# A change to a kernel

A Trainium2 kernel in raw Bass. Each change is traced through the code before it is run; then its result is given, and at the end why.

## The inputs

The reference program's inputs, by name, type and shape:

~~~text
x: float32 [3125, 128]
src: int32 [100000]
dst: int32 [100000]
edge_attr_4: float32 [100000, 4]
edge_type_16: int32 [100000]
edge_weight: float32 [100000]
L0_gnn_msg_W1: float32 [256, 128]
L0_gnn_msg_b1: float32 [128]
L0_gnn_msg_W2: float32 [128, 128]
L0_gnn_msg_b2: float32 [128]
L0_gnn_upd_W1: float32 [256, 128]
L0_gnn_upd_b1: float32 [128]
L0_gnn_upd_W2: float32 [128, 128]
L0_gnn_upd_b2: float32 [128]
L0_gnn_att_W1: float32 [256, 128]
L0_gnn_att_b1: float32 [128]
L0_gnn_att_W2: float32 [128, 1]
L0_gnn_att_b2: float32 [1]
L0_gnn_glb_W: float32 [128, 128]
L0_gnn_glb_b: float32 [128]
L1_gnn_W1: float32 [128, 128]
L1_gnn_W2: float32 [128, 128]
L1_gnn_w_ih: float32 [384, 256]
L1_gnn_w_hh: float32 [384, 128]
L1_gnn_b_ih: float32 [384]
L1_gnn_b_hh: float32 [384]
L2_gnn_W_edge: float32 [4, 128, 128]
L2_gnn_b_edge: float32 [4, 128]
L2_gnn_W_ih: float32 [384, 128]
L2_gnn_W_hh: float32 [384, 128]
L2_gnn_b_ih: float32 [384]
L2_gnn_b_hh: float32 [384]
L3_gnn_bases: float32 [8, 128, 128]
L3_gnn_coefficients: float32 [16, 8]
L3_gnn_self_loop: float32 [128, 128]
~~~

## The kernel

This version passes the check below. Parts that the changes do not touch are left out, as marked.

~~~python
import numpy as np
import concourse.bass as bass
from concourse import mybir
from concourse.alu_op_type import AluOpType as ALU
from contextlib import ExitStack
F32, I32, BF16, F16 = mybir.dt.float32, mybir.dt.int32, mybir.dt.bfloat16, mybir.dt.float16
ACT = mybir.ActivationFunctionType
AX = mybir.AxisListType
P = 128
N = 3125
E = 100000
D = 128
NW = -(-N // P)
NP = NW * P
TAIL = N - (NW - 1) * P
EP = 125
EC = E // EP
QUAD = 4
NQ = 4
NQ0 = 6
ROUND = 48
NT = -(-((E + NW * (P - 1)) // P) // ROUND) * ROUND
NQUADS = -(-((E + NW * (P - 1)) // P) // QUAD)
NTP = NT + QUAD * NQ0
T4, T16 = 4, 16
# ... lines 26 to 31 stand in the diff
COPIES = 16
J = 36
SLOT = 2 * P
WORDS = 5
BINS = NW * NW
STRIPS = NW * T4
ROWS = STRIPS * P
DVE_TILES, ACT_TILES = (NT * share // 100 // COPIES * COPIES for share in (31, 40))
class Count:
    def __init__(self, eng, sem, start=0):
        self.eng, self.sem, self.n = eng, sem, start
    def step(self, ins):
        self.n = self.n + 1
        ins.then_inc(self.sem, 1)
        self.eng.wait_ge(self.sem, self.n)
class Program:
    def __init__(self, nc, ctx):
        self.nc, self.ctx = nc, ctx
        self.sems, self.used = {}, {}
    def sb(self, name, shape, dt=F32, ctx=None):
        self.used[name] = self.used.get(name, 0) + 1
        unique = name if self.used[name] == 1 else f"{name}_{self.used[name]}"
        return (ctx or self.ctx).enter_context(self.nc.sbuf_tensor(unique, shape, dt))
    def sem(self, name):
        if name not in self.sems:
            self.sems[name] = self.ctx.enter_context(self.nc.semaphore(name))
        return self.sems[name]
    def flag(self, eng):
        return eng.value_load(self.in_order[0:1, 0:1], min_val=0, max_val=1)
    def uid(self):
        self.used["uid"] = self.used.get("uid", 0) + 1
        return self.used["uid"]
    def end_phase(self):
        numbers = [s.num for s in self.sems.values()]
        every = range(min(numbers), max(numbers) + 1)
        self.nc.gpsimd.dma_reset(every)
        self.nc.all_engine_barrier()
        self.nc.sync.sem_clear(every)
        self.nc.all_engine_barrier()
def constants(k):
    nc = k.nc
    k.ident = k.sb("ident", [P, P])
    k.before = k.sb("before", [P, P])
    k.upto = k.sb("upto", [P, P])
    k.ones = k.sb("ones", [P, BANK])
    k.zeros = k.sb("zeros", [P, BANK])
    k.head = k.sb("head", [P, P])
    k.lane = k.sb("lane", [P, 1])
    k.tile_no = k.sb("tile_no", [P, NT])
    k.ps = k.ctx.enter_context(nc.psum_tensor("ps", [P, 8, BANK], F32))
    s_set, s_sel = k.sem("s_set"), k.sem("s_sel")
    with nc.Block() as block:
        @block.gpsimd
        def _(eng):
            eng.memset(k.ident[:, :], 0.0).then_inc(s_set, 1)
            eng.memset(k.before[:, :], 1.0).then_inc(s_set, 1)
            eng.memset(k.upto[:, :], 1.0).then_inc(s_set, 1)
            eng.memset(k.head[:, :], 1.0).then_inc(s_set, 1)
            eng.memset(k.ones[:, :], 1.0).then_inc(s_set, 1)
            eng.memset(k.zeros[:, :], 0.0).then_inc(s_set, 1)
            eng.iota(k.tile_no[:, :], [[1, NT]], 0, 0, allow_small_or_imprecise_dtypes=True).then_inc(s_set, 1)
            eng.iota(k.lane[:, :], [[0, 1]], 0, 1, allow_small_or_imprecise_dtypes=True).then_inc(s_set, 1)
            eng.wait_ge(s_set, 8)
            eng.affine_select(out=k.ident[:, :], in_=k.ident[:, :], compare_op=ALU.not_equal, fill=1.0,
                              base=0, pattern=[[-1, P]], channel_multiplier=1).then_inc(s_sel, 1)
            eng.affine_select(out=k.before[:, :], in_=k.before[:, :], compare_op=ALU.is_ge, fill=0.0,
                              base=-1, pattern=[[1, P]], channel_multiplier=-1).then_inc(s_sel, 1)
            eng.affine_select(out=k.upto[:, :], in_=k.upto[:, :], compare_op=ALU.is_ge, fill=0.0,
                              base=0, pattern=[[1, P]], channel_multiplier=-1).then_inc(s_sel, 1)
            eng.affine_select(out=k.head[:, :], in_=k.head[:, :], compare_op=ALU.is_ge, fill=0.0,
                              base=NW - 2, pattern=[[0, P]], channel_multiplier=-1).then_inc(s_sel, 1)
            eng.wait_ge(s_sel, 4)
    k.end_phase()
def route(k, a):
    nc = k.nc
    k.x, k.h, k.hT = k.sb("x", [P, NW, D]), k.sb("h", [P, NW, D]), k.sb("hT", [P, NP])
    k.by_dst = k.sb("by_dst", [P, NTP, D_WORDS])
    k.where = k.sb("where", [1, NTP // QUAD, 2 * QUAD], I32)
    k.loc_rows = nc.dram_tensor("loc_rows", [NB * P, P], BF16, kind="Internal").ap()
    k.first_node = k.sb("first_node", [P, NT])
# ... lines 112 to 115 left out
    with own:
# ... lines 117 to 145 left out
        after = k.sb("after", [EP, EC], I32, early)
# ... lines 147 to 151 left out
        ps = k.ps
# ... lines 153 to 159 left out
        def window_totals(eng, c):
            start = c.n
            with eng.Fori(0, NW) as w:
                c.n = w + start
                c.step(eng.tensor_scalar(eq[:, :], win[:, :], k.tile_no[0:EP, bass.ds(w, 1)], 0.0, ALU.is_equal,
# ... lines 165 to 178 left out
        def window_starts(eng, c):
# ... lines 180 to 216 left out
            c.step(eng.tensor_scalar(past[:, :], k.tile_no[:, :], col[:, 0:1], None, ALU.is_ge))
# ... lines 218 to 220 left out
            for h in range(2):
# ... lines 222 to 224 left out
                c.step(eng.tensor_scalar(to[:, :, QUAD:2 * QUAD], w, float(COL), None, ALU.add))
# ... lines 226 to 240 left out
        def places(eng, c):
            c.step(eng.memset(place[:, :], -1.0))
            start = c.n
            with eng.Fori(0, NW) as w:
                c.n = w * 4 + start
                c.step(eng.tensor_scalar(eq[:, :], win[:, :], k.tile_no[0:EP, bass.ds(w, 1)], None, ALU.is_equal))
# ... lines 247 to 257 left out
        with nc.Block() as block:
# ... lines 259 to 287 left out
            def _(eng):
# ... lines 289 to 314 left out
                for h in range(2):
                    half = slice(h * NT // 2, (h + 1) * NT // 2)
                    c.step(eng.tensor_tensor(shift[0:1, half], k.tile_no[0:1, half], ps[0:1, SHIFT + h, 0:NT // 2], ALU.subtract))
# ... lines 318 to 327 left out
        with nc.Block() as block:
            def copy_tiles(eng, first, last):
                eng.wait_ge(s_raw, 16)
                regs = [eng.alloc_register(f"tile_{k.uid()}") for _ in range(COPIES)]
                with eng.Fori(first // COPIES, last // COPIES) as i:
                    eng.load(regs, tile_of[0:1, bass.ds(i * COPIES, COPIES)])
                    for j, r in enumerate(regs):
                        tile = eng.snap(r, min_val=0, max_val=LT)
                        to, of = k.by_dst[:, bass.ds(i * COPIES + j, 1), :], by_tile[:, bass.ds(tile, 1), :]
                        if eng is nc.scalar:
                            eng.activation(to, of, ACT.Copy)
# ... lines 339 to 359 left out
            def _(eng):
                ordered = k.flag(eng)
                def stage(chunk, h):
                    at = chunk * SC
                    eng.activation(stage_i[:, h, :], dest[:, bass.ds(at, SC)], ACT.Copy).then_inc(s_staged, 1)
                    eng.activation(stage_w[:, h, :, :], pay[:, bass.ds(at, SC), :], ACT.Copy).then_inc(s_staged, 1)
# ... lines 366 to 448 left out
def every(numbers, n):
    return numbers[:, :].rearrange("p (r two) -> p r two", two=2).unsqueeze(1).to_broadcast([P, n, numbers.shape[1] // 2, 2])
def sort_bins(k, own, binned):
# ... lines 452 to 483 left out
    with nc.Block() as block:
# ... lines 485 to 496 left out
        def _(eng):
# ... lines 498 to 509 left out
            def scan(w):
# ... lines 511 to 515 left out
                eng.tensor_tensor(hot[:, w % 3, :, :], own_bin[:, :].unsqueeze(1).to_broadcast([P, NW, J]), window[:, :, :],
# ... lines 517 to 523 left out
                eng.tensor_tensor(word[:, w % 2, :, :, :], hot[:, w % 3, :, :].unsqueeze(1).to_broadcast([P, WORDS, NW, J]),
                                  words[:, :, bass.ds(first, J)].unsqueeze(2).to_broadcast([P, WORDS, NW, J]),
# ... lines 526 to 529 left out
            for w in range(NW):
# ... lines 531 to 533 left out
                q = k.psf[:, (w % 2) * 2 * BANK:(w % 2) * 2 * BANK + F]
                d.step(eng.tensor_tensor(picked[:, :, :].rearrange("p s j -> p (s j)"), q, flat(hot, w % 3), ALU.mult))
                d.step(eng.tensor_reduce(rank[:, :], picked[:, :, :].rearrange("p s j -> p j s"), AX.X, ALU.add))
                d.step(eng.tensor_copy(rank16[:, :, :], rank[:, :].unsqueeze(2).to_broadcast([P, J, 2])))
                for ch in range(CHUNKS):
# ... lines 539 to 541 left out
                    eng.tensor_tensor(in_pairs(place[:, n % 3, :, :]), every(slot_no, CH),
                                      rank16[:, ch * CH:(ch + 1) * CH, :].unsqueeze(2).to_broadcast([P, CH, SLOT // 2, 2]),
# ... lines 544 to 552 left out
        def _(eng):
            def count(w):
# ... lines 555 to 558 left out
                at = (w % 2) * 2 * BANK
                for a, b in ((0, BANK), (BANK, F)):
                    eng.matmul(k.psf[:, at + a:at + b], all_one[:, :], flat(run, w % 2)[:, a:b], start=True, stop=False)
                    last = eng.matmul(k.psf[:, at + a:at + b], lower[:, :], flat(hot, w % 3)[:, a:b], start=False, stop=True)
# ... lines 563 to 593 left out
        def _(eng):
            def store(w):
                eng.wait_ge(s_tr, w + 1)
                for half in range(2):
                    last = eng.activation(binned[:, :, :, w, half],
                                          k.ps[:, TURN + w % 2, half * P:half * P + M].rearrange("p (a s) -> p a s", a=WORDS),
                                          ACT.Copy)
                last.then_inc(s_bin, 1)
            for w in range(NW):
# ... lines 603 to 605 left out
                eng.activation(turned[:, w % 2, :], k.ps[0:M, PERM + w % 2, 0:SLOT], ACT.Copy).then_inc(s_out, 1)
# ... lines 607 to 610 left out
def decode(k, own, binned, src_of, dst_of, pair_of, part_of):
# ... lines 612 to 614 left out
    both = lambda t: flat(t).unsqueeze(2).to_broadcast([P, BINS * 2, 2])
# ... lines 616 to 633 left out
def build_blocks(k, own, src_of, dst_of, pair_of, part_of):
# ... lines 635 to 637 left out
    S = 2 * G
# ... lines 639 to 653 left out
    psf = k.psf
    with nc.Block() as block:
# ... lines 656 to 660 left out
        def _(eng):
            eng.wait_ge(s_set, 2)
            for g in range(GROUPS):
# ... lines 664 to 667 left out
                of = lambda t, n: t[:, at:at + S, :].unsqueeze(2).to_broadcast([P, S, n // 2, 2])
# ... lines 669 to 676 left out
        def _(eng):
            def turn(g):
# ... lines 679 to 681 left out
                for i in range(G):
                    last = eng.transpose(psf[:, BACK * BANK + i * P:BACK * BANK + (i + 1) * P],
                                         ahead[:, g % PIECES, i * P:(i + 1) * P], k.ident[:, :])
                last.then_inc(s_back, 1)
            for g in range(GROUPS):
# ... lines 687 to 699 left out
                for i in range(G):
                    for half in range(2):
                        e = 2 * i + half
                        for j in range(3):
                            last = eng.matmul(psf[:, AHEAD * BANK + i * P:AHEAD * BANK + (i + 1) * P], heavy[:, b, j, e, :],
# ... lines 705 to 712 left out
        def _(eng):
            def put_back(g):
# ... lines 715 to 717 left out
                eng.activation(back[:, g % PIECES, :], psf[:, BACK * BANK:BACK * BANK + G * P], ACT.Copy).then_inc(s_bev, 1)
            for g in range(GROUPS):
# ... lines 720 to 723 left out
                for i in range(G):
                    n = g * G + i
                    eng.wait_ge(s_mm, n + 1)
                    eng.activation(piece[:, g % PIECES, :, i * P:(i + 1) * P],
                                   k.ps[:, n % CNT, :].rearrange("p (t c) -> p t c", t=T4), ACT.Copy).then_inc(s_ev, 1)
                eng.wait_ge(s_ahead, g + 1)
                eng.activation(ahead[:, g % PIECES, :], psf[:, AHEAD * BANK:AHEAD * BANK + G * P], ACT.Copy).then_inc(s_aev, 1)
# ... lines 731 to 734 left out
        def _(eng):
            for half in range(2):
                eng.dma_start(k.more[half * P:(half + 1) * P, :].rearrange("p (n c) -> p n c", n=8),
                              k.zeros[:, 0:NP // 8].unsqueeze(1).to_broadcast([P, 8, NP // 8])).then_inc(s_more, 16)
# ... lines 739 to 760 left out
def build_any(k, own):
# ... lines 762 to 791 left out
    s_strip, s_low, s_split, s_slot, s_line, s_high, s_mark = (k.sem(x) for x in names)
# ... lines 793 to 797 left out
    with nc.Block() as block:
        @block.sync
        def _(eng):
            fits = eng.value_load(k.fits[0:1, 0:1], min_val=0, max_val=1)
            with eng.If(fits < 1):
# ... lines 803 to 810 left out
                for rows_of, col_of in ((lists[0], keys[0]), (lists[1], keys[1]), (pair_list, pair_keys[0]), (weights, by_tile)):
                    column = col_of[:, :, D_W] if col_of is by_tile else col_of[:, :]
# ... lines 813 to 841 left out
        def _(eng):
            fits = eng.value_load(k.fits[0:1, 0:1], min_val=0, max_val=1)
            with eng.If(fits < 1):
# ... lines 845 to 871 left out
                with eng.Fori(0, LT) as i:
# ... lines 873 to 884 left out
                    def twins(key, which, value):
                        c.step(eng.tensor_scalar(same[:, :], others[:, which, :], col(key), None, ALU.is_equal))
                        c.step(eng.scalar_tensor_tensor(twin[:, :], others[:, 1, :], col(keys[1]), same[:, :], ALU.is_equal,
                                                        ALU.mult, accum_out=total[:, :] if value is None else behind[:, :]))
                        if value is not None:
# ... lines 890 to 926 left out
                c.step(eng.tensor_scalar(rows[:, :], k.tile_no[:, 0:STRIPS], float(P), k.lane[:, 0:1], ALU.mult, ALU.add))
# ... lines 928 to 974 left out
def dense_pass(k, own, we, be, more):
    nc = k.nc
    RING, TABLES, PARTS, TAB = 8, 2, 3, NB
    last_b, last_c, wide = NB - 1, (NB - 1) * BANK, NP - (NB - 1) * BANK
# ... lines 979 to 985 left out
    with nc.Block() as block:
# ... lines 987 to 1003 left out
        def _(eng):
            for s in range(NW):
# ... lines 1006 to 1009 left out
                eng.activation(part[:, s % TABLES, 0, :], row, ACT.Copy).then_inc(s_high, 1)
                eng.wait_ge(s_dve, s + 1)
                eng.activation(part[:, s % TABLES, 1, :], row, ACT.Copy).then_inc(s_mid, 1)
            eng.wait_ge(s_pads, 1)
            eng.activation(pads[:, 0:wide], k.ps[:, last_b, 0:wide], ACT.Copy).then_inc(s_turned, 1)
            eng.wait_ge(s_tr, 1)
            eng.activation(turned[:, :], k.ps[:, TAB, 0:P], ACT.Copy).then_inc(s_turned, 1)
        @block.tensor
        def _(eng):
# ... lines 1019 to 1024 left out
            for n in range(STRIPS):
# ... lines 1026 to 1032 left out
                for b, c0, cols, _, _ in ([every[-1]] + every[:-1] if final else every):
                    for m in range(PARTS):
                        last = eng.matmul(k.ps[:, b, 0:cols], part[:, s % TABLES, m, t * D:(t + 1) * D],
                                          strip[:, n % RING, c0:c0 + cols], start=n == 0 and m == 0,
                                          stop=final and m == PARTS - 1, skip_group_check=True)
# ... lines 1038 to 1044 left out
            for b, c0, cols, _, _ in every:
                eng.matmul(k.ps[:, b, 0:cols], turned[:, :], more[:, c0:c0 + cols], start=False, stop=True, skip_group_check=True)
    k.end_phase()
class Where:
    def __init__(self, k, eng, table):
        self.k, self.eng, self.table = k, eng, table
        self.regs = [eng.alloc_register(f"where_{k.uid()}") for _ in range(2 * QUAD)]
    def load(self, quad):
        self.eng.load(self.regs, self.table[0:1, bass.ds(quad, 1), :].rearrange("p g j -> p (g j)"))
        col = [self.eng.snap(r, min_val=0, max_val=(NW - 1) * P) for r in self.regs[:QUAD]]
        scalar = [self.eng.snap(r, min_val=COL, max_val=COL + NW - 1) for r in self.regs[QUAD:]]
        return col, scalar
def banks():
    for b in range(NB):
        n = min(BANK, NP - b * BANK)
        yield b, b * BANK, n, b * BANK // P, n // P
# ... lines 1061 to 1069 left out
def normalise(k, parts=None):
    nc = k.nc
    own = ExitStack()
    with own:
# ... lines 1074 to 1076 left out
        wide = lambda t: t[:, :].unsqueeze(2).to_broadcast([P, NW, D])
        def vector(eng):
# ... lines 1079 to 1087 left out
            for b, _, _, w0, wn in banks():
                part = k.h[:, w0:w0 + wn, :]
                c.step(eng.tensor_tensor(part, part, stat[:, w0:w0 + wn].unsqueeze(2).to_broadcast([P, wn, D]), ALU.mult))
# ... lines 1091 to 1100 left out
            block.vector(vector)
            block.scalar(scalar)
            block.tensor(tensor)
        k.end_phase()
def turn(k, eng, rows, s_ready, s_done, s_free=None):
    for b, _, n, w0, wn in banks():
        eng.wait_ge(s_ready, b + 1)
        if s_free:
            eng.wait_ge(s_free, b + 1)
        for j in range(wn):
            last = eng.transpose(k.ps[:, b, j * P:(j + 1) * P], rows[:, w0 + j, :], k.ident[:, :])
        last.then_inc(s_done, 1)
def evacuate(k, eng, s_full, s_done, cols):
    for b, c0, n, _, _ in banks():
        eng.wait_ge(s_full, b + 1)
        eng.activation(cols[:, c0:c0 + n], k.ps[:, b, 0:n], ACT.Copy).then_inc(s_done, 1)
def table(k, own, weights, width, dram_rows, bias=None, keep=None, shared=None):
    nc = k.nc
    out_n = shared or width
    nb = -(-width // BANK)
    G = 5 if nb == 1 else 1
    st = k.sb("rows", [P, 2, G, out_n], F32, own)
    s_mm, s_row, s_keep = (k.sem(x) for x in ("s_mm", "s_row", "s_keep"))
    s_st = [k.sem(f"s_st{j}") for j in range(2)]
    half = 8 // nb
    cut = out_n if nb == 1 else BANK
    parts = len(dram_rows(0, G, st[:, 0, :, :]))
    with nc.Block() as block:
        @block.tensor
        def _(eng):
            for w in range(NW):
                if w >= half:
                    eng.wait_ge(s_row, (w - half + 1) * nb)
                    if keep is not None:
                        eng.wait_ge(s_keep, w - half + 1)
                for j in range(nb):
                    eng.matmul(k.ps[:, (w % half) * nb + j, :], k.hT[:, w * P:(w + 1) * P],
                               weights[:, j * BANK:(j + 1) * BANK], start=True, stop=True).then_inc(s_mm, 1)
        def rows(eng, w, j):
            g = w // G
            eng.wait_ge(s_mm, w * nb + j + 1)
            if g >= 2:
                eng.wait_ge(s_st[g % 2], 16 * parts * (g // 2))
            dst = st[:, g % 2, w % G, j * BANK:j * BANK + cut]
            src = k.ps[:, (w % half) * nb + j, 0:cut]
            return dst, src
        @block.scalar
        def _(eng):
            if bias is not None and keep is None:
                return
            for w in range(NW):
                for j in range(nb):
                    dst, src = rows(eng, w, j)
                    eng.activation(dst, src, ACT.Copy).then_inc(s_row, 1)
        @block.vector
        def _(eng):
            if keep is not None:
                for w in range(NW):
                    eng.wait_ge(s_row, w + 1)
                    eng.tensor_tensor(keep[:, w, :], k.ps[:, w % 8, shared:width], bias[:, :], ALU.add).then_inc(s_keep, 1)
            elif bias is not None:
                for w in range(NW):
                    for j in range(nb):
                        dst, src = rows(eng, w, j)
                        eng.tensor_tensor(dst, src, bias[:, j * BANK:(j + 1) * BANK], ALU.add).then_inc(s_row, 1)
        @block.sync
        def _(eng):
            for g in range(NW // G):
                eng.wait_ge(s_row, (g + 1) * G * nb)
                for dst, src in dram_rows(g * G, G, st[:, g % 2, :, :]):
                    eng.dma_start(dst, src).then_inc(s_st[g % 2], 16)
            for j in range(2):
                eng.wait_ge(s_st[j], 16 * parts * len(range(j, NW // G, 2)))
    k.end_phase()
def edge_pass(k, own, rows, words, loc, idx, where, weight=None, column=None, flipped=False):
    nc = k.nc
    body = QUAD * NQ
    bodies, rest = divmod(NQUADS, NQ)
    ring = k.sb("ring", [P, NQ * QUAD, D], F32, own)
    mark = k.sb("mark", [P, NQ, QUAD, P], F32, own)
# ... lines 1181 to 1186 stand in the diff
            for q in range(NQ):
                quad(i, q)
        for q in range(rest):
            quad(bodies, q)
# ... lines 1191 to 1196 stand in the diff
                for q in range(NQ):
                    eng.wait_ge(s_full[q], i * (16 * QUAD) + 16 * QUAD)
                    eng.activation(stage[:, q * QUAD:(q + 1) * QUAD], index(i * body + body + q * QUAD, QUAD),
                                   ACT.Copy).then_inc(s_staged, 1)
        @block.gpsimd
        def _(eng):
            def quad(i, q):
                eng.wait_ge(s_staged, i * NQ + q + 1)
                eng.wait_ge(s_done, i * NQ + q + 1)
                eng.sem_inc(s_go, 1)
                for t in range(q * QUAD, (q + 1) * QUAD):
                    eng.indirect_dma_start(ring[:, t, :], None, rows,
                                           bass.IndirectOffsetOnAxis(stage[:, t:t + 1], 0)).then_inc(s_full[q], 16)
            every(eng, quad)
            for q in range(NQ):
                eng.wait_ge(s_full[q], (bodies + (q < rest)) * 16 * QUAD)
        @block.vector
        def _(eng):
# ... lines 1215 to 1221 stand in the diff
                    eng.wait_ge(s_full[q], i * (16 * QUAD) + 16 * QUAD)
# ... lines 1223 to 1228 stand in the diff
            per = 1 if weight is None else 2
            eng.sem_inc(s_done, NQ)
            open_banks(k, eng)
            tiles = Where(k, eng, where)
            def quad(i, q):
                at = i * body + q * QUAD
                cols, scalars = tiles.load(i * NQ + q)
                eng.wait_ge(s_mark, i * (NQ * per) + (q + 1) * per)
                if weight is None:
                    eng.wait_ge(s_full[q], i * (16 * QUAD) + 16 * QUAD)
                for j in range(QUAD):
                    row, marks = ring[:, q * QUAD + j, :], mark[:, q, j, :]
                    left, right = (row, marks) if flipped else (marks, row)
                    last = eng.matmul(k.psf[:, bass.ds(cols[j], P)], left, right, start=False, stop=False,
                                      skip_group_check=True)
                    if column == "weight":
                        last = eng.matmul(k.psf[:, bass.ds(scalars[j], 1)], marks,
                                          words[:, bass.ds(at + j, 1), weight], start=False, stop=False,
                                          skip_group_check=True)
                    if column == "one":
                        last = eng.matmul(k.psf[:, bass.ds(scalars[j], 1)], marks, k.ones[:, 0:1],
                                          start=False, stop=False, skip_group_check=True)
                last.then_inc(s_done, 1)
# ... lines 1252 to 1257 stand in the diff
def close_banks(k, eng):
    for b in range(NB):
        eng.matmul(k.ps[:, b, :], k.zeros[:, 0:P], k.zeros[:, :], start=False, stop=True, skip_group_check=True)
def attention_pass(k, own, rows, here, w_att, b_att):
    nc = k.nc
    NQ = NQ0
    LAG = 2
    in_body, bodies = QUAD * NQ, NT // (QUAD * NQ)
    W2 = 2 * D
    ring = k.sb("ring", [P, NQ * QUAD, W2], F32, own)
    mark = k.sb("mark", [P, NQ, QUAD, P], F32, own)
    spread = k.sb("spread", [P, NQ, QUAD * P], F32, own)
    locs = k.sb("locs", [P, NQ, QUAD * P], BF16, own)
    stage = k.sb("stage", [P, NQ * QUAD], I32, own)
    dot = k.sb("dot", [P, NQ * QUAD], F32, own)
    att = k.sb("att", [P, NQ * QUAD], F32, own)
    s_full = [k.sem(f"s_full{q}") for q in range(NQ)]
    s_locs = [k.sem(f"s_locs{q}") for q in range(NQ)]
    s_staged, s_mark, s_done, s_go = (k.sem(x) for x in ("s_staged", "s_mark", "s_done", "s_go"))
    s_spread, s_exp, s_add, s_dot, s_att, s_msg = (k.sem(x) for x in ("s_spread", "s_exp", "s_add", "s_dot", "s_att", "s_msg"))
    words = k.by_dst
    index = lambda t0, n: words[:, bass.ds(t0, n), D_SRC]
    hid = k.ps[:, 7, :].rearrange("p (s c) -> p s c", s=2)
    with nc.Block() as block:
        @block.sync
        def _(eng):
            def fetch(t0, q):
                eng.dma_start(locs[:, q, :], k.loc_rows[bass.ds(t0, QUAD), :].rearrange("t e -> (t e)").partition_broadcast(P)).then_inc(s_locs[q], 16)
            for q in range(NQ):
                fetch(q * QUAD, q)
            with eng.Fori(0, bodies) as i:
                for q in range(NQ):
                    eng.wait_ge(s_spread, i * NQ + q + 1)
                    fetch(i * in_body + in_body + q * QUAD, q)
            for q in range(NQ):
                eng.wait_ge(s_locs[q], 16 * (bodies + 1))
        @block.gpsimd
        def _(eng):
            with eng.Fori(0, bodies) as i:
                for q in range(NQ):
                    eng.wait_ge(s_staged, i * NQ + q + 1)
                    eng.wait_ge(s_done, i * NQ + q + 1)
                    eng.sem_inc(s_go, 1)
                    for t in range(q * QUAD, (q + 1) * QUAD):
                        eng.indirect_dma_start(ring[:, t, :], None, rows,
                                               bass.IndirectOffsetOnAxis(stage[:, t:t + 1], 0)).then_inc(s_full[q], 16)
            for q in range(NQ):
                eng.wait_ge(s_full[q], bodies * 16 * QUAD)
        @block.vector
        def _(eng):
            def spread_quad(i, q, g):
                eng.wait_ge(s_locs[q], i * 16 + 16)
                eng.wait_ge(s_exp, g * 2 + 2)
                eng.tensor_scalar(spread[:, q, :], locs[:, q, :], k.lane[:, 0:1], None, ALU.is_equal).then_inc(s_spread, 1)
            def body(i, last):
                for q in range(NQ):
                    g = i * NQ + q
                    at = i * in_body + q * QUAD
                    if q + 1 < NQ:
                        spread_quad(i, q + 1, g + 1)
                    elif not last:
                        spread_quad(i + 1, 0, g + 1)
                    eng.wait_ge(s_done, g + 1)
                    eng.tensor_tensor(mark[:, q, :, :], k.tile_no[:, 0:P].unsqueeze(1).to_broadcast([P, QUAD, P]),
                                      words[:, bass.ds(at, QUAD), D_LOC].unsqueeze(2).to_broadcast([P, QUAD, P]),
                                      ALU.is_equal).then_inc(s_mark, 1)
                    eng.wait_ge(s_full[q], i * (16 * QUAD) + 16 * QUAD)
                    for pair in range(2):
                        t = q * QUAD + pair * 2
                        eng.wait_ge(s_exp, g * 2 + (pair + 1 + NQ * 2))
                        eng.tensor_tensor(ring[:, t:t + 2, :], ring[:, t:t + 2, :], hid, ALU.add).then_inc(s_add, 1)
                        for j in (pair * 2, pair * 2 + 1):
                            eng.wait_ge(s_add, g * 2 + (j // 2 + 2))
                            t = q * QUAD + j
                            eng.scalar_tensor_tensor(ring[:, t, D:W2], ring[:, t, D:W2], 0.0, w_att[:, :], ALU.max, ALU.mult,
                                                     accum_out=dot[:, t:t + 1]).then_inc(s_dot, 1)
            eng.sem_inc(s_add, 1)
            spread_quad(0, 0, 0)
            with eng.Fori(0, bodies - 1) as i:
                body(i, False)
            body(bodies - 1, True)
        @block.scalar
        def _(eng):
            for q in range(NQ):
                eng.activation(stage[:, q * QUAD:(q + 1) * QUAD], index(q * QUAD, QUAD), ACT.Copy).then_inc(s_staged, 1)
            with eng.Fori(0, bodies) as i:
                for q in range(NQ):
                    g = i * NQ + q
                    eng.wait_ge(s_full[q], i * (16 * QUAD) + 16 * QUAD)
                    eng.activation(stage[:, q * QUAD:(q + 1) * QUAD], index(i * in_body + in_body + q * QUAD, QUAD),
                                   ACT.Copy).then_inc(s_staged, 1)
                    eng.wait_ge(s_dot, g * QUAD + QUAD)
                    eng.activation(att[:, q * QUAD:(q + 1) * QUAD], dot[:, q * QUAD:(q + 1) * QUAD], ACT.Sigmoid,
                                   bias=b_att[:, 0:1]).then_inc(s_att, 1)
                    eng.wait_ge(s_att, g + 1)
                    for j in range(QUAD):
                        t = q * QUAD + j
                        eng.activation(ring[:, t, 0:D], ring[:, t, 0:D], ACT.Relu, scale=att[:, t:t + 1]).then_inc(s_msg, 1)
        @block.tensor
        def _(eng):
            tiles = Where(k, eng, k.where)
            def expand(g, q, pair, cols):
                eng.wait_ge(s_add, g * 2 + (pair + 1))
                for j in range(2):
                    t = pair * 2 + j
                    last = eng.matmul(hid[:, j, :], spread[:, q, t * P:(t + 1) * P], here[:, bass.ds(cols[t] * 2, W2)],
                                      start=True, stop=True)
                last.then_inc(s_exp, 1)
            def body(i, last):
                for q in range(NQ):
                    g = i * NQ + q
                    more = q + LAG < NQ or not last
                    if more:
                        ahead, _ = tiles.load(g + LAG)
                    now, scalar = tiles.load(g)
                    if more:
                        eng.wait_ge(s_spread, g + (LAG + 1))
                    eng.wait_ge(s_mark, g + 1)
                    for j in range(QUAD):
                        if more and j % 2 == 0:
                            expand(g + LAG, (q + LAG) % NQ, j // 2, ahead)
                        eng.wait_ge(s_msg, g * QUAD + (j + 1))
                        eng.matmul(k.psf[:, bass.ds(now[j], D)], mark[:, q, j, :], ring[:, q * QUAD + j, 0:D],
                                   start=False, stop=False, skip_group_check=True)
                        done = eng.matmul(k.psf[:, bass.ds(scalar[j], 1)], mark[:, q, j, :],
                                          att[:, q * QUAD + j:q * QUAD + j + 1], start=False, stop=False,
                                          skip_group_check=True)
                    done.then_inc(s_done, 1)
            eng.sem_inc(s_done, NQ)
            eng.sem_inc(s_exp, NQ * 2)
            open_banks(k, eng)
            for g in range(LAG):
                first, _ = tiles.load(g)
                eng.wait_ge(s_spread, g + 1)
                for pair in range(2):
                    expand(g, g, pair, first)
            with eng.Fori(0, bodies - 1) as i:
                body(i, False)
            body(bodies - 1, True)
            close_banks(k, eng)
    k.end_phase()
def accumulated(k, rows, column=None):
    s_a, s_v = k.sem("s_a"), k.sem("s_v")
    flat = rows.rearrange("p w d -> p (w d)") if len(rows.shape) == 3 else rows
    with k.nc.Block() as block:
        @block.scalar
        def _(eng):
            for b, c0, n, _, _ in banks():
                if b % 2:
                    eng.activation(flat[:, c0:c0 + n], k.ps[:, b, 0:n], ACT.Copy).then_inc(s_a, 1)
        @block.vector
        def _(eng):
            for b, c0, n, _, _ in banks():
                if not b % 2:
                    eng.tensor_copy(flat[:, c0:c0 + n], k.ps[:, b, 0:n]).then_inc(s_v, 1)
            if column is not None:
                eng.tensor_copy(column, k.psf[:, COL:COL + NW]).then_inc(s_v, 1)
    k.end_phase()
def layer0(k, a):
    nc = k.nc
    own = ExitStack()
    with own:
        sb = lambda name, shape, dt=F32: k.sb(name, shape, dt, own)
        w1 = sb("w1", [P, 4 * D])
        bias1 = sb("bias1", [P, 2 * D])
        w2, b2 = sb("w2", [P, D]), sb("b2", [P, D])
        u1, u2 = sb("u1", [P, 2, D]), sb("u2", [P, D])
        c1, c2 = sb("c1", [P, 1]), sb("c2", [P, D])
        wg, bg = sb("wg", [P, D]), sb("bg", [P, D])
        w_att, b_att = sb("w_att", [P, D]), sb("b_att", [P, 1])
        glob = sb("glob", [P, D])
        here = sb("here", [P, NW, 2 * D])
        mean_wide = sb("mean_wide", [P, P])
        att_sum = sb("att_sum", [P, NW])
        mean = sb("mean", [P, 1])
        rows = nc.dram_tensor("rows0", [NP, 2 * D], F32, kind="Internal").ap()
        L = "L0_gnn_"
        wide = lambda v: a[L + v].partition_broadcast(P)
        load_all(k, [(w1[:, 0:D], a[L + "msg_W1"][0:D, :]), (w1[:, D:2 * D], a[L + "att_W1"][0:D, :]),
                     (w1[:, 2 * D:3 * D], a[L + "msg_W1"][D:2 * D, :]), (w1[:, 3 * D:4 * D], a[L + "att_W1"][D:2 * D, :]),
                     (bias1[:, 0:D], wide("msg_b1")), (bias1[:, D:2 * D], wide("att_b1")),
                     (w2[:, :], a[L + "msg_W2"]), (b2[:, :], wide("msg_b2")),
                     (u1[:, :, :], a[L + "upd_W1"].rearrange("(s p) d -> p s d", p=P)), (u2[:, :], a[L + "upd_W2"]),
                     (c1[:, :], a[L + "upd_b1"]), (c2[:, :], wide("upd_b2")),
                     (wg[:, :], a[L + "glb_W"]), (bg[:, :], wide("glb_b")),
                     (w_att[:, :], a[L + "att_W2"].partition_broadcast(P)), (b_att[:, :], wide("att_b2"))], "w0")
        s_dve, s_mean, s_g = k.sem("s_dve"), k.sem("s_mean"), k.sem("s_g")
        with nc.Block() as block:
            @block.vector
            def _(eng):
                c = Count(eng, s_dve)
                c.step(eng.tensor_reduce(mean[:, :], k.hT[:, 0:N], AX.X, ALU.add))
                c.step(eng.tensor_scalar(mean[:, :], mean[:, :], 1.0 / N, None, ALU.mult))
                eng.tensor_scalar(mean_wide[:, :], k.ones[:, 0:P], mean[:, 0:1], None, ALU.mult).then_inc(s_mean, 1)
                eng.wait_ge(s_g, 1)
                c.step(eng.tensor_tensor(glob[:, :], k.ps[:, 0, 0:D], bg[:, :], ALU.add))
                c.step(eng.scalar_tensor_tensor(glob[:, :], glob[:, :], 0.0, c2[:, :], ALU.max, ALU.add))
            @block.tensor
            def _(eng):
                eng.wait_ge(s_mean, 1)
                eng.matmul(k.ps[:, 0, 0:D], mean_wide[:, :], wg[:, :], start=True, stop=True).then_inc(s_g, 1)
        k.end_phase()
        with nc.Fori(0, 2) as _step:
            with ExitStack() as inner:
                table(k, inner, w1, 4 * D, lambda w0, n, st: [(rows[w0 * P:(w0 + n) * P, :].rearrange("(w p) d -> p w d", p=P), st)],
                      bias=bias1, keep=here, shared=2 * D)
            with ExitStack() as inner:
                attention_pass(k, inner, rows, here.rearrange("p w d -> p (w d)"), w_att, b_att)
            with ExitStack() as inner:
                agg = k.sb("agg", [P, NW, D], F32, inner)
                aggT, zT = k.sb("aggT", [P, NP], F32, inner), k.sb("zT", [P, NP], F32, inner)
                accumulated(k, agg, att_sum[:, :])
                update0(k, agg, aggT, zT, att_sum, w2, b2, u1, c1, u2, glob)
        s_x = k.sem("s_x")
# ... lines 1472 to 1476 left out
def update0(k, agg, aggT, zT, att_sum, w2, b2, u1, c1, u2, glob):
    S = {n: (k.sem(f"s_pe_{n}"), k.sem(f"s_ev_{n}")) for n in "ABCDEF"}
    s_dve = k.sem("s_dve")
    with k.nc.Block() as block:
# ... lines 1481 to 1507 left out
        def _(eng):
            for name, out in (("A", aggT), ("C", aggT), ("D", zT), ("F", k.hT)):
                for b, c0, n, _, _ in banks():
# ... lines 1511 to 1513 left out
                    else:
                        eng.activation(out[:, c0:c0 + n], k.ps[:, b, 0:n], ACT.Copy).then_inc(S[name][1], 1)
        @block.vector
        def _(eng):
            c = Count(eng, s_dve)
            for b, c0, n, w0, wn in banks():
                eng.wait_ge(S["B"][0], b + 1)
                for j in range(wn):
                    ins = eng.scalar_tensor_tensor(agg[:, w0 + j, :], b2[:, :], att_sum[:, w0 + j:w0 + j + 1],
                                                   k.ps[:, b, j * P:(j + 1) * P], ALU.mult, ALU.add)
                ins.then_inc(S["B"][1], 1)
            for b, c0, n, w0, wn in banks():
                eng.wait_ge(S["E"][0], b + 1)
                part = k.h[:, w0:w0 + wn, :]
                c.step(eng.tensor_tensor(part, part, glob[:, :].unsqueeze(1).to_broadcast([P, wn, D]), ALU.add))
# ... lines 1529 to 1534 left out
    R, Z, I, H = range(4)
# ... lines 1536 to 1582 left out
    both = k.sb("b_both", [P, 3], F32, own)
# ... lines 1584 to 1614 left out
def mean_passes(k, own, wn, mix, sums):
# ... lines 1616 to 1618 left out
    diag, wide = k.sb("diag", [P, 2, BANK], F32, own), k.sb("wide", [P, 2, BANK], F32, own)
# ... lines 1620 to 1625 left out
    R, B = lambda i: 2 * (i % 4), lambda i: 2 * (i % 4) + 1
    with nc.Block() as block:
# ... lines 1628 to 1636 left out
        def _(eng):
# ... lines 1638 to 1649 left out
            def spread(i):
# ... lines 1651 to 1653 left out
                eng.tensor_tensor(diag[:, i % 2, 0:cols].rearrange("p (w d) -> p w d", d=P),
                                  k.ident[:, :].unsqueeze(1).to_broadcast([P, wn_, P]),
                                  safe[:, m, w0:w0 + wn_].unsqueeze(2).to_broadcast([P, wn_, P]), ALU.mult).then_inc(s_diag, 1)
# ... lines 1657 to 1683 left out
        def _(eng):
            for m in range(2):
                for b, c0, cols, _, _ in every:
# ... lines 1687 to 1690 left out
                    eng.activation(mix[m][:, c0:c0 + cols], k.ps[:, b, 0:cols], ACT.Copy).then_inc(s_out, 1)
            for i, (m, b, c0, cols, _, _) in enumerate(steps):
# ... lines 1693 to 1695 left out
                eng.activation(wide[:, i % 2, 0:cols], k.ps[:, R(i), 0:cols], ACT.Copy).then_inc(s_wide, 1)
    k.end_phase()
def layer1(k, a):
    nc = k.nc
    own = ExitStack()
    with own:
# ... lines 1702 to 1705 left out
        ih, hh, both, bi, bh = gru_weights(k, own, a, "L1_", 2, [(wn[0][:, :], a["L1_W1T"]), (wn[1][:, :], a["L1_W2T"])])
        with ExitStack() as inner:
            mean_passes(k, inner, wn, mix, sums)
        with ExitStack() as inner:
            buf = [k.sb(f"gru{j}", [P, 2, BANK], F32, inner) for j in range(4)]
            gru(k, [(mix[0], ih[:, 0, :]), (mix[1], ih[:, 1, :])], hh, both[:, 0:1], both[:, 1:2], bi[:, 2:3], bh[:, 2:3], buf)
        add_turned(k)
def layer2(k, a):
    nc = k.nc
    own = ExitStack()
    with own:
# ... lines 1717 to 1719 left out
        buf = [sb(f"gru{j}", [P, 2, BANK]) for j in range(4)]
        ih, hh, both, bi, bh = gru_weights(k, own, a, "L2_", 1, [(we[:, :], a["L2_We"]),
                                                                 (be[:, :], a["L2_be"].partition_broadcast(P)),
                                                                 (more[:, :], k.more[0:P, :])])
# ... lines 1724 to 1728 left out
def layer3(k, a, out):
    nc = k.nc
    own = ExitStack()
    with own:
# ... lines 1733 to 1743 left out
        with early:
            rel = k.sb("rel", [P, T16, D], F32, early)
            part = k.sb("part3", [P, T16, D], F32, early)
            with nc.Block() as block:
                @block.vector
                def _(eng):
                    c = Count(eng, s_dve)
                    for b in range(8):
                        out_ = rel if b == 0 else part
                        c.step(eng.tensor_tensor(out_[:, :, :], bases[:, b, :].unsqueeze(1).to_broadcast([P, T16, D]),
                                                 coef[:, :, b].unsqueeze(2).to_broadcast([P, T16, D]), ALU.mult))
# ... lines 1755 to 1765 left out
        with nc.Block() as block:
# ... lines 1767 to 1774 left out
            def _(eng):
# ... lines 1776 to 1778 left out
                for b, c0, n, w0, wn in banks():
                    part, x = agg[:, w0:w0 + wn, :], k.x[:, w0:w0 + wn, :]
                    c.step(eng.tensor_tensor(part, part, deg[:, w0:w0 + wn].unsqueeze(2).to_broadcast([P, wn, D]), ALU.mult))
# ... lines 1782 to 1790 left out
def build(nc, a, out):
    with ExitStack() as ctx:
        k = Program(nc, ctx)
        constants(k)
        k.psf = k.ps[:, :, :].rearrange("p b c -> p (b c)")
# ... lines 1796 to 1831 left out
~~~

## The check

Each version is built for the chip and then run in the instruction-level simulator with its race detector on. The run must end, and the outputs must be finite and agree with the reference within bounds. A version can fail by a data race, a semaphore race, a deadlock, NaN or inf, wrong values, a read of memory that it has not written, or a refusal by the build. The simulator fills memory that was never written with NaN and refuses most reads of bytes that still belong to an earlier tile.

## Change 1, to the kernel above

~~~diff
--- before.py
+++ after.py
@@ -26,6 +26,7 @@
 BANK = 512
 NB = -(-NP // BANK)
 COL = NP
+LANES = 7 * BANK
 D_LOC, D_W, D_SRC, D_T4, D_T16, D_A, D_B, D_BIN, D_WORDS = 0, 1, 2, 3, 4, 5, 6, 7, 8
 SC = 16
 LT = -(-E // P)
@@ -1181,6 +1182,7 @@
     stage = k.sb("stage", [P, NQ * QUAD], I32, own)
     s_full = [k.sem(f"s_full{q}") for q in range(NQ)]
     s_staged, s_mark, s_done, s_go = (k.sem(x) for x in ("s_staged", "s_mark", "s_done", "s_go"))
+    s_lanes = k.sem("s_lanes")
     index = lambda t0, n: words[:, bass.ds(t0, n), idx]
     def every(eng, quad):
         with eng.Fori(0, bodies) as i:
@@ -1191,6 +1193,7 @@
     with nc.Block() as block:
         @block.scalar
         def _(eng):
+            lanes_in_psum(k, eng, s_lanes)
             for q in range(NQ):
                 eng.activation(stage[:, q * QUAD:(q + 1) * QUAD], index(q * QUAD, QUAD), ACT.Copy).then_inc(s_staged, 1)
             with eng.Fori(0, bodies) as i:
@@ -1215,7 +1218,7 @@
             def quad(i, q):
                 at = i * body + q * QUAD
                 eng.wait_ge(s_done, i * NQ + q + 1)
-                eng.tensor_tensor(mark[:, q, :, :], k.tile_no[:, 0:P].unsqueeze(1).to_broadcast([P, QUAD, P]),
+                eng.tensor_tensor(mark[:, q, :, :], k.psf[:, LANES:LANES + P].unsqueeze(1).to_broadcast([P, QUAD, P]),
                                   words[:, bass.ds(at, QUAD), loc].unsqueeze(2).to_broadcast([P, QUAD, P]),
                                   ALU.is_equal).then_inc(s_mark, 1)
                 if weight is not None:
@@ -1223,6 +1226,7 @@
                     part = ring[:, q * QUAD:(q + 1) * QUAD, :]
                     eng.tensor_tensor(part, part, words[:, bass.ds(at, QUAD), weight].unsqueeze(2)
                                       .to_broadcast([P, QUAD, D]), ALU.mult).then_inc(s_mark, 1)
+            eng.wait_ge(s_lanes, 1)
             every(eng, quad)
         @block.tensor
         def _(eng):
@@ -1252,6 +1256,8 @@
             every(eng, quad)
             close_banks(k, eng)
     k.end_phase()
+def lanes_in_psum(k, eng, s_lanes):
+    eng.activation(k.psf[:, LANES:LANES + P], k.tile_no[:, 0:P], ACT.Copy).then_inc(s_lanes, 1)
 def open_banks(k, eng):
     for b in range(NB):
         eng.matmul(k.ps[:, b, :], k.zeros[:, 0:P], k.zeros[:, :], start=True, stop=False, skip_group_check=True)
~~~

### Trace

1. Hunks, in the diff's order.
 - `LANES = 7 * BANK` = 3584 is a new PSUM column.
 - `s_lanes = k.sem("s_lanes")` is one more semaphore in `edge_pass`.
 - The scalar block begins with `lanes_in_psum(k, eng, s_lanes)`.
 - In `mark`'s `tensor_tensor`, in0 becomes `k.psf[:, LANES:LANES + P]` instead of `k.tile_no[:, 0:P]`.
 - Vector gains `eng.wait_ge(s_lanes, 1)` before `every(eng, quad)`.
 - The new module function copies `tile_no[:, 0:P]` to PSUM on ScalarE and increments `s_lanes`.

2. Range of the region. `ps` is `[P, 8, BANK]` F32, so `psf` has 4096 columns. The slice is 3584..3711, inside bank 7 (3584..4095), and takes 512 of its 2048 bytes. It is in bounds and no SBUF is added.

3. Does TensorE write bank 7 in this pass? NW = ceil(3125/128) = 25, NP = 3200, NB = ceil(3200/512) = 7. `open_banks` and `close_banks` loop `b in range(NB)`, banks 0..6, columns up to 3583. The main matmul writes `bass.ds(cols[j], P)`, where `Where.load` bounds `cols` by `max_val=(NW - 1) * P` = 3072, so the last column is 3199. The column matmuls write 3200..3224, in bank 6. Bank 7 is untouched by TensorE for the first, middle and last quads, and `start=True` in `open_banks` clears bits only in banks 0..6.

4. Can there be a bank collision? The Trainium skill's PSUM page says that two engines on one bank and quadrant at once collide, while different banks run clean. TensorE uses banks 0..6, and VectorE reads bank 7 throughout. ScalarE writes bank 7 once and afterwards, in the printed scalar lines, writes only `stage` from `words`. The remaining pair is ScalarE's write against VectorE's first read, taken next.

5. Is that pair ordered? The writer is `eng.activation(k.psf[:, LANES:LANES + P], ...).then_inc(s_lanes, 1)`, and the increment rides on the activation itself, so it fires at completion. VectorE executes `eng.wait_ge(s_lanes, 1)` before the loop and before the rest quads. One increment, one threshold: 1 is met only after all 128 columns land. Every later read follows that wait on the same queue. Nothing overwrites the region within the pass.

6. Who wrote the source? `k.tile_no` is filled by GpSimd's `iota` in `constants`, counted in `s_set` to 8, and followed by `end_phase` barriers. NT = ceil(806/48)*48 = 816, so 0:128 is inside it. The values are 0..127 in every partition, exact in fp32 through Copy. The comparison therefore gives the same marks as before; out-of-range locs still match nothing.

7. Operand legality. ScalarE writes F32 to PSUM, a 4-byte dtype at a 4-byte multiple. VectorE reads in0 from PSUM and in1 `words` from SBUF: one PSUM tensor input, within the limit of one. The broadcast shape is still `[P, QUAD, P]`, with a later dim of step 0, and dim 0 steps one row. Output `mark` stays in SBUF. GpSimd and DMA do not touch PSUM. `k.psf` is set in `build` just after `constants`, and `lanes_in_psum` is a module name resolved at call time.

8. Does the semaphore survive repeated passes? `k.sem` stores it in `self.sems`, so the `end_phase` at the end of `edge_pass` includes its number in `range(min, max + 1)`, with barriers before and after `sem_clear`. A second call starts from 0, increments to 1 and waits for 1. A wait met by a stale value would need a skipped clear, and `edge_pass` ends in `k.end_phase()`. No other printed line increments `s_lanes`.

9. Could bank 7 have an older access in flight? `table` uses banks up to 7 (`w % half` with `half` 8 when nb is 1), and attention's `hid` is bank 7. Both end in `end_phase`, whose barriers follow the evacuations. Afterwards `accumulated` reads only banks 0..6 and COL, so leftover lanes in bank 7 do no harm. A later matmul there from `table` has `start=True` and overwrites. Callers of `edge_pass` are left out; a value kept in bank 7 across the pass would be lost, yet no printed line shows one.

10. Does the new wait create a cycle? ScalarE issues the lanes copy first, with no wait ahead of it. Then come four stage copies (`s_staged` 1..4). VectorE waits for lanes, then `s_done` ≥ 1, which TensorE supplies at once with `sem_inc(s_done, NQ)` = 4. TensorE waits for `s_mark` after `open_banks`; GpSimd waits for `s_staged` and `s_done`. Nothing needed by the lanes copy depends on VectorE. For the unweighted case per = 1, for the weighted case per = 2; `s_mark` counts are unchanged, as the new increment goes to its own semaphore.

11. Weighing. No fault is found. The riskiest new access is VectorE's read of bank 7 while ScalarE fills it and TensorE accumulates. It is closed by `eng.wait_ge(s_lanes, 1)` for ScalarE and by `range(NB)` with `max_val=(NW - 1) * P` for TensorE. The residual risk is in the callers left out. The forecast is that the version passes.

Verdict before the run: it passes the check (chance of passing: 91 in 100).

### Result

The version passed the check. It also gave the right result on a Trainium2 chip.

## Why change 1 passed

A near version failed with a data race:

~~~text
PsumBankConflict: PSUM bank conflict (core 0): PE WRITE(ps) and the earlier DVE READ(ps) both use PSUM bank 6, partitions 0-31, and nothing orders them: the earlier instruction is DVE instruction #1474 and engine PE is only synchronized with DVE instructions through #1470.
Prior Instruction I-16542 : DVE TensorTensor out=[dt.float32@mark_set+1024:[[3072, 128], [1, 512]]] in=[dt.float32@ps_set+3232:[[4096, 128], [0, 4], [1, 128]], dt.float32@by_dst_set:R[DVE_tmp_16549][[6720, 128], [8, 4], [0, 128]]] op=AluOpType.is_equal  update:S[s_mark]++1
[cut]
~~~

From that version to this one (the hunks that bear on the fault; 7 others are left out):

~~~diff
--- before.py
+++ after.py
@@ -27,5 +27,5 @@
 NB = -(-NP // BANK)
 COL = NP
-LANES = -(-(COL + NW) // 16) * 16
+LANES = 7 * BANK
 D_LOC, D_W, D_SRC, D_T4, D_T16, D_A, D_B, D_BIN, D_WORDS = 0, 1, 2, 3, 4, 5, 6, 7, 8
 SC = 16
@@ -1233,5 +1233,5 @@
             per = 1 if weight is None else 2
             eng.sem_inc(s_done, NQ)
-            open_banks(k, eng).then_inc(s_open, 1)
+            open_banks(k, eng)
             tiles = Where(k, eng, where)
             def quad(i, q):
@@ -1257,14 +1257,9 @@
             close_banks(k, eng)
     k.end_phase()
-def lanes_in_psum(k, eng, s_open, s_lanes, w_att=None):
-    eng.wait_ge(s_open, 1)
-    ins = eng.activation(k.psf[:, LANES:LANES + P], k.tile_no[:, 0:P], ACT.Copy)
-    if w_att is not None:
-        ins = eng.activation(k.psf[:, LANES + P:LANES + 2 * P], w_att[:, :], ACT.Copy)
-    ins.then_inc(s_lanes, 1)
+def lanes_in_psum(k, eng, s_lanes):
+    eng.activation(k.psf[:, LANES:LANES + P], k.tile_no[:, 0:P], ACT.Copy).then_inc(s_lanes, 1)
 def open_banks(k, eng):
     for b in range(NB):
-        last = eng.matmul(k.ps[:, b, :], k.zeros[:, 0:P], k.zeros[:, :], start=True, stop=False, skip_group_check=True)
-    return last
+        eng.matmul(k.ps[:, b, :], k.zeros[:, 0:P], k.zeros[:, :], start=True, stop=False, skip_group_check=True)
 def close_banks(k, eng):
     for b in range(NB):
~~~

The riskiest access is VectorE's repeated read of the lane numbers through PSUM while TensorE accumulates. `LANES = 7 * BANK` keeps it right: columns 3584 to 3711 lie in bank 7. NB is 7, so `open_banks` and `close_banks` stop at bank 6, and the quad matmuls reach at most column 3224. ScalarE's one write to bank 7 is ordered before every read by the increment on the activation and `eng.wait_ge(s_lanes, 1)`.

The near version used `LANES = -(-(COL + NW) // 16) * 16` = 3232, free columns but inside bank 6 (3072 to 3583). Its `s_open` ordered only the opening matmuls before the lane copy. VectorE may run ahead on `s_done`, so its read for a later quad (`ps_set+3232`, output `mark_set+1024`, slot 2) has no order against TensorE's writes to bank 6. The row of 3072 elements in `mark_set` is 6 * 4 * 128, so the read reported is in `attention_pass` (`NQ = NQ0`), not in `edge_pass`. The near version's lines there are among the hunks left out; the passing version reads `k.tile_no` in that pass, whose `hid` uses bank 7. The message names that DVE read and a `PE WRITE(ps)`, with PE synchronised only through DVE #1470 and not #1474. It does not name the matmul; an accumulation for an earlier quad is likely.

The deciding rule is on the Trainium skill's PSUM page and in the message: two engines conflict by bank and quadrant, even at disjoint columns. The page reports different banks running clean. The chip result given covers the passing version; none is given for the near version.

The trace in hindsight. The forecast was right. Steps 3 and 4 decided it: TensorE's range ends in bank 6 and VectorE's read is in bank 7. Step 5 closed the remaining ScalarE to VectorE pair with `eng.wait_ge(s_lanes, 1)`. The recount agrees: NW = 25, NP = 3200, NB = 7, NT = 816, lanes 3584 to 3711, last scalar column 3224. Step 9 left open whether callers keep a value in bank 7, as they are left out; the correct result settles that for the tested input. Step 6's "out-of-range locs still match nothing" rests on padding values that are not printed.

To carry over. When a constant operand moves into PSUM beside a running accumulation, check that its bank, not merely its columns, is one that TensorE never writes during the pass, and that its one fill is ordered before the first read.
